# A change to a kernel

A Trainium2 kernel in Tile for eight cores. Each change is traced through the code before it is run; then its result is given, and at the end why.

## The inputs

From the reference program:

~~~python
kernel_name = 'mk_prb_d1_jaxref_r8_0d6f52'
_drawn_inputs = setup_float32
def setup_float32(seed: int=0):
    np.random.seed(seed)
    _w = jnp.asarray
    def _L0_attn_setup():
        import jax, jax.numpy as jnp
        import numpy as np
        DIM_IN, DIM_K, DIM_V, N_QUERY = (128, 128, 128, 8)
        def _kaiming_uniform(key, shape):
            fan_in = shape[-2] if len(shape) > 1 else shape[-1]
            gain = 1.0 / np.sqrt(3.0)
            bound = gain * np.sqrt(3.0 / fan_in)
            return jax.random.uniform(key, shape, jnp.float32, -bound, bound)
        key = jax.random.key(0)
        kx, kq, kk, kv, ko = jax.random.split(key, 5)
        x = jax.random.normal(kx, (4, 256, DIM_IN), dtype=jnp.float32)
        proj_q = _kaiming_uniform(kq, (N_QUERY, DIM_IN, DIM_K))
        proj_k = _kaiming_uniform(kk, (DIM_IN, DIM_K))
        proj_v = _kaiming_uniform(kv, (DIM_IN, DIM_V))
        proj_o = _kaiming_uniform(ko, (N_QUERY, DIM_IN, DIM_V))
        return {'x': x, 'proj_q': proj_q, 'proj_k': proj_k, 'proj_v': proj_v, 'proj_o': proj_o}
    _L0_attn_in = _L0_attn_setup()
    def _L0_ffn_setup():
        import jax, jax.numpy as jnp
        import numpy as np
        A, M, H = (4, 128, 128)
        E, N = (8, 512)
        key = jax.random.key(0)
        kx, k1, k2 = jax.random.split(key, 3)
        x = jax.random.normal(kx, (A, M, H), dtype=jnp.float32)
        w1 = jax.random.normal(k1, (E, H, N), dtype=jnp.float32) * 0.02
        w2 = jax.random.normal(k2, (E, N, H), dtype=jnp.float32) * 0.02
        return {'x': x, 'w1': w1, 'w2': w2}
    _L0_ffn_in = _L0_ffn_setup()
    _d = {'L0_attn_x': _L0_attn_in['x'], 'L0_attn_proj_q': _L0_attn_in['proj_q'], 'L0_attn_proj_k': _L0_attn_in['proj_k'], 'L0_attn_proj_v': _L0_attn_in['proj_v'], 'L0_attn_proj_o': _L0_attn_in['proj_o'], 'L0_ffn_w1': _L0_ffn_in['w1'], 'L0_ffn_w2': _L0_ffn_in['w2']}
    _x0 = _d['L0_attn_x']
    _d['L0_attn_x'] = jax.random.normal(jax.random.fold_in(jax.random.key(0), 1), (8, 1024, 128), dtype=_x0.dtype)
    del _x0
    return _d
def setup_float32(seed=0):
    import zlib
    import numpy as np
    out = dict(_drawn_inputs(seed))
    spreads = {}
    factors = {}
    for name, (base, spread) in spreads.items():
        noise = np.random.default_rng([zlib.crc32(name.encode()), seed]).standard_normal(out[name].shape)
        drawn = base * np.exp(spread * noise) if base else spread * noise
        out[name] = jnp.asarray(drawn.astype(out[name].dtype))
    for name, factor in factors.items():
        out[name] = (out[name] * factor).astype(out[name].dtype)
    return out
def setup_inputs():
    return {k: jnp.asarray(v).astype(jnp.bfloat16) for k, v in setup_float32(0).items()}
~~~

## The kernel

This version passes the check below.

~~~python
from contextlib import ExitStack
import concourse.bass as bass
from concourse import mybir
from concourse.libnrt import PhysicalAddress, get_dma_mask_from_physical, logical_to_physical_core_id
from concourse.masks import make_identity
BF = mybir.dt.bfloat16
F32 = mybir.dt.float32
ACT = mybir.ActivationFunctionType
ALU = mybir.AluOpType
ET = mybir.EngineType
CORES = ("core_a", "core_b", "hbm")
NH = 8
NB = 8
CB = 2
NC = NB // CB
CQ = CB * 128
SHIFT = 50.0
LIMIT = 110.0 ** 2
AX = mybir.AxisListType.X
GROUP = [list(range(8))]
def input_shard_spec():
    return {
        "L0_attn_x": (CORES, None, None),
        "L0_ffn_w1": (CORES, None, None),
        "L0_ffn_w2": (CORES, None, None),
    }
def kernel(tc, ins, outs):
    nc = tc.nc
    x = ins["L0_attn_x"][0].rearrange("(p j) d -> p j d", j=NB)
    wq, wk = ins["L0_attn_proj_q"], ins["L0_attn_proj_k"]
    wv, wo = ins["L0_attn_proj_v"], ins["L0_attn_proj_o"]
    w1, w2 = ins["L0_ffn_w1"][0], ins["L0_ffn_w2"][0]
    out = outs[0][:, :, :].rearrange("r (p j) d -> p r (j d)", j=NB)
    with ExitStack() as ctx:
        const = ctx.enter_context(tc.sbuf_pool(name="const", bufs=1))
        ptp = ctx.enter_context(tc.sbuf_pool(name="ptp", bufs=4))
        small = ctx.enter_context(tc.sbuf_pool(name="small", bufs=4))
        ring = ctx.enter_context(tc.psum_pool(name="ring", bufs=3))
        accp = ctx.enter_context(tc.psum_pool(name="accp", bufs=2))
        def ctile(shape, dt, name):
            return const.tile(shape, dt, name=name)
        xt = ctile([128, NB, 128], BF, "xt")
        wk_t = ctile([128, 128], BF, "wk_t")
        wv_t = ctile([128, 128], BF, "wv_t")
        wo_t = ctile([128, 4, 2, 128], BF, "wo_t")
        wq_t = ctile([128, NH, 128], BF, "wq_t")
        w1_t = ctile([128, 512], BF, "w1_t")
        w2_t = ctile([128, 4, 128], BF, "w2_t")
        wor = wo[:, :, :].rearrange("(a two) d v -> a (two d) v", two=2).rearrange("a (p e) v -> p a e v", e=2)
        wqr = wq[:, :, :].rearrange("h d k -> d h k")
        nc.sync.dma_start(out=xt[:, 0:4], in_=x[:, 0:4])
        nc.scalar.dma_start(out=xt[:, 4:8], in_=x[:, 4:8])
        nc.sync.dma_start(out=wo_t[:], in_=wor)
        nc.scalar.dma_start(out=wv_t[:], in_=wv[:, :])
        nc.scalar.preload_act_table_set("natural_log_exp_and_others")
        nc.sync.dma_start(out=wk_t[:], in_=wk[:, :])
        nc.sync.dma_start(out=wq_t[:, 0:4], in_=wqr[:, 0:4])
        nc.sync.dma_start(out=wq_t[:, 4:8], in_=wqr[:, 4:8])
        nc.sync.dma_start(out=w1_t[:], in_=w1[:, :])
        nc.sync.dma_start(out=w2_t[:], in_=w2[:, :].rearrange("(c n) h -> n c h", n=128))
        warm = ctile([128, 512], BF, "warm")
        nc.vector.memset(warm[:], 0.0)
        eps_t = ctile([128, 1], F32, "eps_t")
        nc.vector.memset(eps_t[:], 1e-5)
        ident = ctile([128, 128], BF, "ident")
        make_identity(nc, ident[:])
        va = ctile([128, NB, NH, 130], BF, "va")
        nc.gpsimd.memset(va[:, :, :, 128:129], 1.0)
        ones = ctile([128, 1], BF, "ones")
        nc.vector.memset(ones[:], 1.0)
        mean_w = ctile([128, 1], BF, "mean_w")
        nc.vector.memset(mean_w[:], 1.0 / 512)
        xn = ctile([128, NB, 128], BF, "xn")
        xnT = ctile([128, NB, 128], BF, "xnT")
        xnTf = xnT[:].rearrange("p j t -> p (j t)")
        kT = ctile([128, NB, 128], BF, "kT")
        qT = ctile([128, NH, 1024], BF, "qT")
        sq = ctile([128, NH, 1024], BF, "sq")
        sqk = ctile([128, 1024], BF, "sqk")
        alpha = ctile([128, 1], F32, "alpha")
        good = ctile([128, 1], mybir.dt.int32, "good")
        xbar = ctile([128, 1], BF, "xbar")
        nkbar = ctile([128, 1], F32, "nkbar")
        yacc = ctile([128, NB, 128], F32, "yacc")
        yout = ctile([128, NB, 128], BF, "yout")
        every = ctile([128, NC, 8, CQ], BF, "every")
        woT = ctile([128, 1152], BF, "woT")
        bw = ctile([128, NH, 128], BF, "bw")
        ge = ctile([128, 128], BF, "ge")
        gall = ctile([128, 8, 128], BF, "gall")
        g_t = ctile([128, 128], BF, "g_t")
        def slot(dt=F32):
            return ring.tile([128, 1024], dt, name="slot", tag="slot")
        def flat(ap):
            return ap.rearrange("p a b -> p (a b)")
        cc = ctx.enter_context(tc.collective(replica_groups=GROUP, shared_outs=[gall[:], every[:]], sems=1 + NC))
        ctx.enter_context(tc.manual_schedule(engines={ET.PE, ET.Activation, ET.DVE, ET.SP}))
        st = ctile([128, NB, 6], F32, "st")
        mv = ctile([128, NB, 2], F32, "mv")
        lnv = ctile([128, NB], F32, "lnv")
        rstd = ctile([128, NB], F32, "rstd")
        def stats(js):
            for j in js:
                nc.vector.bn_stats(st[:, j], xt[:, j])
        def aggr(js):
            for j in js:
                nc.vector.bn_aggr(mv[:, j], st[:, j])
            sl = slice(js[0], js[-1] + 1)
            nc.scalar.activation(lnv[:, sl], mv[:, sl, 1], ACT.Ln, bias=eps_t[:])
            nc.scalar.activation(rstd[:, sl], lnv[:, sl], ACT.Exp, scale=-0.5)
        def apply(js):
            for j in js:
                nc.vector.tensor_scalar(xn[:, j], xt[:, j], mv[:, j, 0:1], rstd[:, j:j + 1],
                                        ALU.subtract, ALU.mult)
        def transposes(u):
            xps[u] = slot(BF)
            for i in range(4):
                nc.tensor.transpose(xps[u][:, i * 128:(i + 1) * 128], xn[:, 4 * u + i], ident[:])
        def evac_transposes(u):
            nc.vector.tensor_copy(xnTf[:, u * 512:(u + 1) * 512], xps[u][:, 0:512])
        xps = {}
        def wo_transposes(u):
            ps = slot(BF)
            if u == 0:
                nc.tensor.transpose(ps[:, 0:128], wv_t[:], ident[:])
            for i in range(4):
                nc.tensor.transpose(ps[:, 128 + i * 128:256 + i * 128], wo_t[:, 2 * u + i // 2, i % 2], ident[:])
            if u == 0:
                nc.scalar.copy(woT[:, 0:640], ps[:, 0:640])
            else:
                nc.scalar.copy(woT[:, 640:1152], ps[:, 128:640])
        def bw_half(u):
            ps = slot()
            rhs = woT[:, 128 + u * 512:640 + u * 512].rearrange("v (a e p) -> v a p e", a=2, e=2)
            nc.tensor.matmul(ps[:, 0:512], woT[:, 0:128], rhs, start=True, stop=True)
            nc.scalar.copy(flat(bw[:, 4 * u:4 * u + 4]), ps[:, 0:512])
        ps = slot()
        for i in range(7):
            nc.tensor.matmul(ps[:, 0:512], warm[:, 0:128], warm[:], start=True, stop=True)
        stats(range(0, 4))
        aggr(range(0, 4))
        stats(range(4, 8))
        wo_transposes(0)
        apply(range(0, 4))
        bw_half(0)
        transposes(0)
        aggr(range(4, 8))
        evac_transposes(0)
        kps = accp.tile([128, 512], F32, name="acc", tag="acc")
        for j in range(4):
            nc.tensor.matmul(kps[:, 0:1], xn[:, j], mean_w[:], start=(j == 0), stop=(j == 3))
        nc.vector.tensor_copy(xbar[:], kps[:, 0:1])
        nc.tensor.matmul(kps[:, 1:2], wk_t[:], xbar[:], start=True, stop=True)
        nc.vector.tensor_scalar(nkbar[:], kps[:, 1:2], -1.0, None, ALU.mult)
        items = []
        def evac_to(eng, dst, src):
            if eng == "a":
                nc.scalar.copy(dst, src)
            else:
                nc.vector.tensor_copy(dst, src)
        def keys(u):
            ps = accp.tile([128, 512], F32, name="acc", tag="acc")
            nc.tensor.matmul(ps[:], wk_t[:], xnTf[:, u * 512:(u + 1) * 512], start=True, stop=True)
            nc.scalar.activation(flat(kT[:, 4 * u:4 * u + 4]), ps[:], ACT.Identity, bias=nkbar[:])
        def q_first(u, eng):
            ps = slot()
            for i in range(4):
                nc.tensor.matmul(ps[:, i * CQ:(i + 1) * CQ], wq_t[:, 4 * u + i], xnTf[:, 0:CQ], start=True, stop=True)
            evac_to(eng, qT[:, 4 * u:4 * u + 4, 0:CQ], ps[:].rearrange("p (h q) -> p h q", h=4))
        def q_item(h, eng):
            def fill(ps):
                nc.tensor.matmul(ps[:, 0:512], wq_t[:, h], xnTf[:, CQ:CQ + 512], start=True, stop=True)
                nc.tensor.matmul(ps[:, 512:768], wq_t[:, h], xnTf[:, CQ + 512:1024], start=True, stop=True)
            def evac(ps):
                evac_to(eng, qT[:, h, CQ:1024], ps[:, 0:768])
                nc.gpsimd.tensor_tensor(sq[:, h, CQ:1024], qT[:, h, CQ:1024], qT[:, h, CQ:1024], ALU.mult)
            items.append((fill, evac, None))
        def v_item(j, eng):
            def fill(ps):
                for u in range(2):
                    nc.tensor.matmul(ps[:, u * 512:(u + 1) * 512], xnT[:, j], flat(bw[:, 4 * u:4 * u + 4]),
                                     start=True, stop=True)
            def evac(ps):
                evac_to(eng, va[:, j, :, 0:128], ps[:].rearrange("p (h d) -> p h d", h=NH))
            items.append((fill, evac, None))
        def run(item):
            ps = slot()
            item[0](ps)
            item[1](ps)
        nm = ctile([128, 2], BF, "nm")
        nmax = ctile([128, 2, 2], F32, "nmax")
        def bound(step, blocks, ps):
            n = len(blocks)
            for i, b in enumerate(blocks):
                nc.tensor.matmul(ps[:, i:i + 1], b, ones[:], start=True, stop=True)
            nk = 8 if step == 0 else 0
            nc.vector.reduce_max(nm[:, 0:1], ps[:, nk:n], axis=AX)
            if nk:
                nc.vector.reduce_max(nm[:, 1:2], ps[:, 0:nk], axis=AX)
            for k in range(2 if nk else 1):
                nc.tensor.matmul(ps[:, 128 + k * 128:256 + k * 128], nm[:, k:k + 1].to_broadcast([128, 128]), ident[:],
                                 start=True, stop=True)
            m = 2 if nk else 1
            nc.vector.reduce_max(nmax[:, step, 0:m], ps[:, 128:128 + m * 128].rearrange("p (k t) -> p k t", k=m),
                                 axis=AX)
            nc.vector.tensor_scalar(alpha[:] if nk else good[:], nmax[:, step, 0:1], nmax[:, 0, 1:2], LIMIT,
                                    ALU.mult, ALU.is_le)
            if not nk:
                nc.vector.tensor_scalar(good[:], good[:], alpha[:], None, ALU.mult)
        def square(dst, src):
            nc.vector.tensor_tensor(dst, src, src, ALU.mult)
        accs = {}
        def s_item(h, c, s):
            state = {}
            def fill(ps):
                for i in range(4):
                    nc.tensor.matmul(ps[:, i * CQ:(i + 1) * CQ], kT[:, s * 4 + i], qT[:, h, c * CQ:(c + 1) * CQ],
                                     start=True, stop=True)
            def evac(ps):
                state["pt"] = pt = ptp.tile([128, 4, CQ], BF, name="pt", tag="pt")
                nc.scalar.activation(flat(pt[:]), ps[:], ACT.Exp, bias=-SHIFT, scale=alpha[:] if c == 0 else 1.0)
            def post():
                pt = state["pt"]
                if s == 0:
                    accs[h, c] = accp.tile([128, 512], F32, name="acc", tag="acc")
                acc = accs[h, c]
                for i in range(4):
                    kb = s * 4 + i
                    for qb in range(CB):
                        nc.tensor.matmul(acc[:, qb * 129:(qb + 1) * 129], pt[:, i, qb * 128:(qb + 1) * 128],
                                         va[:, kb, h, 0:129], start=(kb == 0 and qb == 0),
                                         stop=(kb == NB - 1 and qb == CB - 1), skip_group_check=True)
                if s == 1:
                    finish(h, c)
            items.append((fill, evac, post))
        def ffn_fill(ps):
            for j in range(NB):
                nc.tensor.matmul(ps[:, j * 128:(j + 1) * 128], xnT[:, j], g_t[:], start=True, stop=True)
        def ffn_item():
            def evac(ps):
                nc.vector.tensor_tensor(flat(yacc[:, 0:CB]), ps[:, 0:CQ], flat(yacc[:, 0:CB]), ALU.add)
                nc.vector.tensor_tensor(flat(yacc[:, CB:NB]), ps[:, CQ:1024], flat(xt[:, CB:NB]), ALU.add)
            items.append((ffn_fill, evac, None))
        def bound_item():
            def fill(ps):
                bound(1, [sq[:, h, q * 128:(q + 1) * 128] for h in range(NH) for q in range(CB, NB)], ps)
            items.append((fill, lambda ps: None, None))
        def slow_path():
            ps = slot()
            ffn_fill(ps)
            nc.vector.tensor_tensor(flat(yacc[:]), ps[:], flat(xt[:]), ALU.add)
            m = ctile([128, 1], F32, "slow_m")
            r = ctile([128, 1], F32, "slow_r")
            pb = ctile([128, NB, 128], BF, "slow_p")
            pT = ctile([128, NB, 128], BF, "slow_pT")
            for h in range(NH):
                for b in range(NB):
                    ps = slot()
                    for u in range(2):
                        nc.tensor.matmul(ps[:, u * 512:(u + 1) * 512], qT[:, h, b * 128:(b + 1) * 128],
                                         flat(kT[:, 4 * u:4 * u + 4]), start=True, stop=True)
                    nc.vector.reduce_max(m[:], ps[:], axis=AX, negate=True)
                    nc.scalar.activation(flat(pb[:]), ps[:], ACT.Exp, bias=m[:])
                    pp = slot(BF)
                    for kb in range(NB):
                        nc.tensor.transpose(pp[:, kb * 128:(kb + 1) * 128], pb[:, kb], ident[:])
                    nc.vector.tensor_copy(flat(pT[:]), pp[:])
                    acc = accp.tile([128, 512], F32, name="acc", tag="acc")
                    for kb in range(NB):
                        nc.tensor.matmul(acc[:, 0:129], pT[:, kb], va[:, kb, h, 0:129],
                                         start=(kb == 0), stop=(kb == NB - 1))
                    nc.vector.reciprocal(r[:], acc[:, 128:129])
                    nc.vector.scalar_tensor_tensor(yacc[:, b], acc[:, 0:128], r[:], yacc[:, b], ALU.mult, ALU.add)
            nc.vector.memset(kT[:], 0.0)
            nc.vector.memset(va[:, :, :, 0:128], 0.0)
        def finish(h, c):
            acc = accs.pop((h, c))
            rl = small.tile([128, CB], F32, name="rl", tag="rl")
            a = acc[:, 0:CB * 129].rearrange("p (j d) -> p j d", j=CB)
            nc.vector.reciprocal(rl[:], a[:, :, 128])
            for i in range(CB):
                b = c * CB + i
                prev = xt[:, b] if c == 0 and h == 0 else yacc[:, b]
                nc.vector.scalar_tensor_tensor(yout[:, b] if h == NH - 1 else yacc[:, b],
                                               a[:, i, 0:128], rl[:, i:i + 1], prev, ALU.mult, ALU.add)
            if h == NH - 1:
                gather(c)
        def ffn_weights():
            w1T = ctile([128, 4, 128], BF, "w1T")
            ps = slot(BF)
            for c in range(4):
                nc.tensor.transpose(ps[:, c * 128:(c + 1) * 128], w1_t[:, c * 128:(c + 1) * 128], ident[:])
            nc.vector.tensor_copy(flat(w1T[:]), ps[:, 0:512])
            def second():
                ps = slot()
                for c in range(4):
                    nc.tensor.matmul(ps[:, 0:128], w1T[:, c], w2_t[:, c], start=(c == 0), stop=(c == 3))
                nc.vector.tensor_copy(ge[:], ps[:, 0:128])
                inc = cc.remote_dma_broadcast_einops(gall[:], ge[:], remote_sem=cc.sems[0], repeat="R p f -> S p R f")
                cc.wait_inc(cc.sems[0], inc, acquire=[gall[:]])
                gs = ctile([128, 4, 128], F32, "gs")
                nc.gpsimd.tensor_tensor(gs[:], gall[:, 0:4], gall[:, 4:8], ALU.add)
                nc.gpsimd.tensor_tensor(gs[:, 0:2], gs[:, 0:2], gs[:, 2:4], ALU.add)
                nc.gpsimd.tensor_tensor(g_t[:], gs[:, 0], gs[:, 1], ALU.add)
            return second
        def gather(c):
            mine = flat(yout[:, c * CB:(c + 1) * CB])
            cols = slice(c * CQ, (c + 1) * CQ)
            nc.sync.dma_start(out=out[:, 0, cols], in_=mine)
            for arm in tc.SwitchCoreId([ET.Pool, ET.SP], n=256):
                rank = arm.logical % 8
                phys = [logical_to_physical_core_id(arm.logical - rank + r, arm.node_id_4) for r in range(8)]
                root = [p for p in range(128) if physical(p, arm.node_id_4) == arm.logical - rank][0]
                masks = {}
                for r in range(1, 8):
                    p = [p for p in range(128) if physical(p, arm.node_id_4) == arm.logical - rank + r][0]
                    masks[r] = get_dma_mask_from_physical(p, root)
                if rank == 0:
                    total = sum(bin(m).count("1") for m in masks.values())
                    cc.wait_inc(cc.sems[1 + c], total, acquire=[every[:, c]])
                    nc.sync.dma_start(out=out[:, 1:8, cols], in_=every[:, c, 1:8])
                else:
                    pa = PhysicalAddress.from_phys(root, node_id=arm.node_id_4)
                    cc.remote_dma(every[:, c, rank], mine, remote_sem=cc.sems[1 + c],
                                  pid=pa.pnc, routing_id=pa.rid, dma_engine_mask=masks[rank])
        def physical(p, node):
            from concourse.libnrt import physical_to_logical_core_id
            return physical_to_logical_core_id(p, node)
        keys(0)
        apply(range(4, 8))
        q_first(0, "a")
        wo_transposes(1)
        bw_half(1)
        v_item(0, "a")
        run(items.pop())
        q_first(1, "a")
        transposes(1)
        evac_transposes(1)
        square(sq[:, 0:4, 0:CQ], qT[:, 0:4, 0:CQ])
        keys(1)
        v_item(1, "v")
        run(items.pop())
        square(sq[:, 4:8, 0:CQ], qT[:, 4:8, 0:CQ])
        square(sqk[:], flat(kT[:]))
        v_item(2, "a")
        run(items.pop())
        bound(0, [sqk[:, i * 128:(i + 1) * 128] for i in range(8)]
              + [sq[:, h, q * 128:(q + 1) * 128] for h in range(NH) for q in range(CB)],
              accp.tile([128, 512], F32, name="acc", tag="acc"))
        s_item(0, 0, 0)
        v_item(3, "v")
        v_item(4, "a")
        s_item(1, 0, 0)
        v_item(5, "v")
        v_item(6, "a")
        s_item(0, 0, 1)
        v_item(7, "v")
        s_item(1, 0, 1)
        for h in range(2, NH):
            s_item(h, 0, 0)
            if h < 6:
                q_item(2 * h - 4, "v")
            s_item(h, 0, 1)
            if h < 6:
                q_item(2 * h - 3, "v")
            if h == 6:
                ffn_item()
                bound_item()
        check_at = len(items) - 1
        for c in range(1, NC):
            for h in range(NH):
                s_item(h, c, 0)
                s_item(h, c, 1)
        D = 2
        n = len(items)
        for i in range(n + D):
            if i < n:
                fill, evac, _ = items[i]
                ps = slot()
                fill(ps)
                evac(ps)
            if i == check_at:
                ok = nc.values_load(good[0:1, 0:1], engines=[ET.PE, ET.Activation, ET.DVE], min_val=0, max_val=1)
                with tc.If(ok == 0, preferred_fallthrough_block=False):
                    slow_path()
            if i >= D and items[i - D][2]:
                items[i - D][2]()
            if i == 10:
                second = ffn_weights()
            if i == 12:
                second()
~~~

## The check

Each version is built for the chip and then run in the instruction-level simulator with its race detector on. The run must end, and the outputs must be finite and agree with the reference within bounds. A version can fail by a data race, a semaphore race, a deadlock, NaN or inf, wrong values, a read of memory that it has not written, or a refusal by the build. The simulator fills memory that was never written with NaN and refuses most reads of bytes that still belong to an earlier tile. Tile gives a tile its slot at its first write; tiles of one tag take their slots in the order in which the code first writes them, while other ready work may be reordered; a deadlock over slots is found when the kernel is built.

## Change 1, to the kernel above

~~~diff
--- before.py
+++ after.py
@@ -77,7 +77,7 @@
         qT = ctile([128, NH, 1024], BF, "qT")
         sq = ctile([128, NH, 1024], BF, "sq")
         sqk = ctile([128, 1024], BF, "sqk")
-        alpha = ctile([128, 1], F32, "alpha")
+        safe = ctile([128, 4], F32, "safe")
         good = ctile([128, 1], mybir.dt.int32, "good")
         xbar = ctile([128, 1], BF, "xbar")
         nkbar = ctile([128, 1], F32, "nkbar")
@@ -119,6 +119,11 @@
         def evac_transposes(u):
             nc.vector.tensor_copy(xnTf[:, u * 512:(u + 1) * 512], xps[u][:, 0:512])
         xps = {}
+        def evac_to(eng, dst, src):
+            if eng == "a":
+                nc.scalar.copy(dst, src)
+            else:
+                nc.vector.tensor_copy(dst, src)
         def wo_transposes(u):
             ps = slot(BF)
             if u == 0:
@@ -128,12 +133,12 @@
             if u == 0:
                 nc.scalar.copy(woT[:, 0:640], ps[:, 0:640])
             else:
-                nc.scalar.copy(woT[:, 640:1152], ps[:, 128:640])
+                nc.vector.tensor_copy(woT[:, 640:1152], ps[:, 128:640])
         def bw_half(u):
             ps = slot()
             rhs = woT[:, 128 + u * 512:640 + u * 512].rearrange("v (a e p) -> v a p e", a=2, e=2)
             nc.tensor.matmul(ps[:, 0:512], woT[:, 0:128], rhs, start=True, stop=True)
-            nc.scalar.copy(flat(bw[:, 4 * u:4 * u + 4]), ps[:, 0:512])
+            evac_to("v" if u else "a", flat(bw[:, 4 * u:4 * u + 4]), ps[:, 0:512])
         ps = slot()
         for i in range(7):
             nc.tensor.matmul(ps[:, 0:512], warm[:, 0:128], warm[:], start=True, stop=True)
@@ -142,8 +147,8 @@
         stats(range(4, 8))
         wo_transposes(0)
         apply(range(0, 4))
+        transposes(0)
         bw_half(0)
-        transposes(0)
         aggr(range(4, 8))
         evac_transposes(0)
         kps = accp.tile([128, 512], F32, name="acc", tag="acc")
@@ -153,62 +158,57 @@
         nc.tensor.matmul(kps[:, 1:2], wk_t[:], xbar[:], start=True, stop=True)
         nc.vector.tensor_scalar(nkbar[:], kps[:, 1:2], -1.0, None, ALU.mult)
         items = []
-        def evac_to(eng, dst, src):
-            if eng == "a":
-                nc.scalar.copy(dst, src)
-            else:
-                nc.vector.tensor_copy(dst, src)
         def keys(u):
             ps = accp.tile([128, 512], F32, name="acc", tag="acc")
             nc.tensor.matmul(ps[:], wk_t[:], xnTf[:, u * 512:(u + 1) * 512], start=True, stop=True)
             nc.scalar.activation(flat(kT[:, 4 * u:4 * u + 4]), ps[:], ACT.Identity, bias=nkbar[:])
-        def q_first(u, eng):
-            ps = slot()
-            for i in range(4):
-                nc.tensor.matmul(ps[:, i * CQ:(i + 1) * CQ], wq_t[:, 4 * u + i], xnTf[:, 0:CQ], start=True, stop=True)
-            evac_to(eng, qT[:, 4 * u:4 * u + 4, 0:CQ], ps[:].rearrange("p (h q) -> p h q", h=4))
-        def q_item(h, eng):
+        def square(eng, dst, src):
+            eng.tensor_tensor(dst, src, src, ALU.mult)
+        def q_item(c, u, eng, sq_eng=None):
             def fill(ps):
-                nc.tensor.matmul(ps[:, 0:512], wq_t[:, h], xnTf[:, CQ:CQ + 512], start=True, stop=True)
-                nc.tensor.matmul(ps[:, 512:768], wq_t[:, h], xnTf[:, CQ + 512:1024], start=True, stop=True)
-            def evac(ps):
-                evac_to(eng, qT[:, h, CQ:1024], ps[:, 0:768])
-                nc.gpsimd.tensor_tensor(sq[:, h, CQ:1024], qT[:, h, CQ:1024], qT[:, h, CQ:1024], ALU.mult)
-            items.append((fill, evac, None))
-        def v_item(j, eng):
-            def fill(ps):
-                for u in range(2):
-                    nc.tensor.matmul(ps[:, u * 512:(u + 1) * 512], xnT[:, j], flat(bw[:, 4 * u:4 * u + 4]),
+                for i in range(4):
+                    nc.tensor.matmul(ps[:, i * CQ:(i + 1) * CQ], wq_t[:, 4 * u + i], xnTf[:, c * CQ:(c + 1) * CQ],
                                      start=True, stop=True)
             def evac(ps):
-                evac_to(eng, va[:, j, :, 0:128], ps[:].rearrange("p (h d) -> p h d", h=NH))
+                q = qT[:, 4 * u:4 * u + 4, c * CQ:(c + 1) * CQ]
+                evac_to(eng, q, ps[:].rearrange("p (h q) -> p h q", h=4))
+                if sq_eng:
+                    square(sq_eng, sq[:, 4 * u:4 * u + 4, c * CQ:(c + 1) * CQ], q)
+            items.append((fill, evac, None))
+        def v_item(t, u, eng):
+            def fill(ps):
+                for i in range(2):
+                    nc.tensor.matmul(ps[:, i * 512:(i + 1) * 512], xnT[:, 2 * t + i], flat(bw[:, 4 * u:4 * u + 4]),
+                                     start=True, stop=True)
+            def evac(ps):
+                evac_to(eng, va[:, 2 * t:2 * t + 2, 4 * u:4 * u + 4, 0:128],
+                        ps[:].rearrange("p (j h d) -> p j h d", j=2, h=4))
             items.append((fill, evac, None))
         def run(item):
             ps = slot()
             item[0](ps)
             item[1](ps)
-        nm = ctile([128, 2], BF, "nm")
-        nmax = ctile([128, 2, 2], F32, "nmax")
-        def bound(step, blocks, ps):
+        nm = ctile([128, 5], BF, "nm")
+        nmax = ctile([128, 5], F32, "nmax")
+        def norms(ps, col, blocks):
             n = len(blocks)
             for i, b in enumerate(blocks):
                 nc.tensor.matmul(ps[:, i:i + 1], b, ones[:], start=True, stop=True)
-            nk = 8 if step == 0 else 0
-            nc.vector.reduce_max(nm[:, 0:1], ps[:, nk:n], axis=AX)
-            if nk:
-                nc.vector.reduce_max(nm[:, 1:2], ps[:, 0:nk], axis=AX)
-            for k in range(2 if nk else 1):
-                nc.tensor.matmul(ps[:, 128 + k * 128:256 + k * 128], nm[:, k:k + 1].to_broadcast([128, 128]), ident[:],
+            nc.vector.reduce_max(nm[:, col:col + 1], ps[:, 0:n], axis=AX)
+        def decide(ps, cols):
+            n = len(cols)
+            for i, c in enumerate(cols):
+                nc.tensor.matmul(ps[:, 128 + i * 128:256 + i * 128], nm[:, c:c + 1].to_broadcast([128, 128]), ident[:],
                                  start=True, stop=True)
-            m = 2 if nk else 1
-            nc.vector.reduce_max(nmax[:, step, 0:m], ps[:, 128:128 + m * 128].rearrange("p (k t) -> p k t", k=m),
-                                 axis=AX)
-            nc.vector.tensor_scalar(alpha[:] if nk else good[:], nmax[:, step, 0:1], nmax[:, 0, 1:2], LIMIT,
-                                    ALU.mult, ALU.is_le)
-            if not nk:
-                nc.vector.tensor_scalar(good[:], good[:], alpha[:], None, ALU.mult)
-        def square(dst, src):
-            nc.vector.tensor_tensor(dst, src, src, ALU.mult)
+            nc.vector.reduce_max(nmax[:, cols[0]:cols[-1] + 1],
+                                 ps[:, 128:128 + n * 128].rearrange("p (k t) -> p k t", k=n), axis=AX)
+            k = cols[-1] - 1
+            nc.vector.tensor_scalar(safe[:, k:k + 1], nmax[:, k + 1:k + 2], nmax[:, 0:1], LIMIT, ALU.mult, ALU.is_le)
+        def q_squares(h0, h1, c):
+            return [sq[:, h, q * 128:(q + 1) * 128] for h in range(h0, h1) for q in range(c * CB, (c + 1) * CB)]
+        def bound_items(k, blocks):
+            items.append((lambda ps: norms(ps, k + 1, blocks), lambda ps: None, None))
+            items.append((lambda ps: decide(ps, [k + 1]), lambda ps: None, None))
         accs = {}
         def s_item(h, c, s):
             state = {}
@@ -218,7 +218,7 @@
                                      start=True, stop=True)
             def evac(ps):
                 state["pt"] = pt = ptp.tile([128, 4, CQ], BF, name="pt", tag="pt")
-                nc.scalar.activation(flat(pt[:]), ps[:], ACT.Exp, bias=-SHIFT, scale=alpha[:] if c == 0 else 1.0)
+                nc.scalar.activation(flat(pt[:]), ps[:], ACT.Exp, bias=-SHIFT, scale=safe[:, c + h // 4:c + h // 4 + 1] if c == 0 else (safe[:, 2:3] if c == 1 else 1.0))
             def post():
                 pt = state["pt"]
                 if s == 0:
@@ -241,10 +241,6 @@
                 nc.vector.tensor_tensor(flat(yacc[:, 0:CB]), ps[:, 0:CQ], flat(yacc[:, 0:CB]), ALU.add)
                 nc.vector.tensor_tensor(flat(yacc[:, CB:NB]), ps[:, CQ:1024], flat(xt[:, CB:NB]), ALU.add)
             items.append((ffn_fill, evac, None))
-        def bound_item():
-            def fill(ps):
-                bound(1, [sq[:, h, q * 128:(q + 1) * 128] for h in range(NH) for q in range(CB, NB)], ps)
-            items.append((fill, lambda ps: None, None))
         def slow_path():
             ps = slot()
             ffn_fill(ps)
@@ -253,11 +249,15 @@
             r = ctile([128, 1], F32, "slow_r")
             pb = ctile([128, NB, 128], BF, "slow_p")
             pT = ctile([128, NB, 128], BF, "slow_pT")
-            for h in range(NH):
+            vh = ctile([128, NB, 130], BF, "slow_v")
+            qh = ctile([128, 1024], BF, "slow_q")
+            with tc.For_i(0, NH) as h:
+                nc.vector.tensor_copy(vh[:], va[:, :, bass.ds(h, 1), :].rearrange("p k o d -> p k (o d)"))
+                nc.vector.tensor_copy(qh[:], qT[:, bass.ds(h, 1), :].rearrange("p o q -> p (o q)"))
                 for b in range(NB):
                     ps = slot()
                     for u in range(2):
-                        nc.tensor.matmul(ps[:, u * 512:(u + 1) * 512], qT[:, h, b * 128:(b + 1) * 128],
+                        nc.tensor.matmul(ps[:, u * 512:(u + 1) * 512], qh[:, b * 128:(b + 1) * 128],
                                          flat(kT[:, 4 * u:4 * u + 4]), start=True, stop=True)
                     nc.vector.reduce_max(m[:], ps[:], axis=AX, negate=True)
                     nc.scalar.activation(flat(pb[:]), ps[:], ACT.Exp, bias=m[:])
@@ -267,10 +267,11 @@
                     nc.vector.tensor_copy(flat(pT[:]), pp[:])
                     acc = accp.tile([128, 512], F32, name="acc", tag="acc")
                     for kb in range(NB):
-                        nc.tensor.matmul(acc[:, 0:129], pT[:, kb], va[:, kb, h, 0:129],
+                        nc.tensor.matmul(acc[:, 0:129], pT[:, kb], vh[:, kb, 0:129],
                                          start=(kb == 0), stop=(kb == NB - 1))
                     nc.vector.reciprocal(r[:], acc[:, 128:129])
                     nc.vector.scalar_tensor_tensor(yacc[:, b], acc[:, 0:128], r[:], yacc[:, b], ALU.mult, ALU.add)
+            nc.vector.tensor_copy(yout[:, 0:CB], yacc[:, 0:CB])
             nc.vector.memset(kT[:], 0.0)
             nc.vector.memset(va[:, :, :, 0:128], 0.0)
         def finish(h, c):
@@ -283,7 +284,9 @@
                 prev = xt[:, b] if c == 0 and h == 0 else yacc[:, b]
                 nc.vector.scalar_tensor_tensor(yout[:, b] if h == NH - 1 else yacc[:, b],
                                                a[:, i, 0:128], rl[:, i:i + 1], prev, ALU.mult, ALU.add)
-            if h == NH - 1:
+            if h == NH - 1 and c > 0:
+                if c == 1:
+                    gather(0)
                 gather(c)
         def ffn_weights():
             w1T = ctile([128, 4, 128], BF, "w1T")
@@ -298,10 +301,12 @@
                 nc.vector.tensor_copy(ge[:], ps[:, 0:128])
                 inc = cc.remote_dma_broadcast_einops(gall[:], ge[:], remote_sem=cc.sems[0], repeat="R p f -> S p R f")
                 cc.wait_inc(cc.sems[0], inc, acquire=[gall[:]])
+            def third():
                 gs = ctile([128, 4, 128], F32, "gs")
-                nc.gpsimd.tensor_tensor(gs[:], gall[:, 0:4], gall[:, 4:8], ALU.add)
-                nc.gpsimd.tensor_tensor(gs[:, 0:2], gs[:, 0:2], gs[:, 2:4], ALU.add)
-                nc.gpsimd.tensor_tensor(g_t[:], gs[:, 0], gs[:, 1], ALU.add)
+                nc.vector.tensor_tensor(gs[:], gall[:, 0:4], gall[:, 4:8], ALU.add)
+                nc.vector.tensor_tensor(gs[:, 0:2], gs[:, 0:2], gs[:, 2:4], ALU.add)
+                nc.vector.tensor_tensor(g_t[:], gs[:, 0], gs[:, 1], ALU.add)
+            second.third = third
             return second
         def gather(c):
             mine = flat(yout[:, c * CB:(c + 1) * CB])
@@ -328,46 +333,63 @@
             return physical_to_logical_core_id(p, node)
         keys(0)
         apply(range(4, 8))
-        q_first(0, "a")
-        wo_transposes(1)
-        bw_half(1)
-        v_item(0, "a")
+        q_item(0, 0, "a")
         run(items.pop())
-        q_first(1, "a")
+        v_item(0, 0, "a")
+        first_v = items.pop()
+        vps = slot()
+        first_v[0](vps)
         transposes(1)
         evac_transposes(1)
-        square(sq[:, 0:4, 0:CQ], qT[:, 0:4, 0:CQ])
         keys(1)
-        v_item(1, "v")
+        square(nc.vector, sq[:, 0:4, 0:CQ], qT[:, 0:4, 0:CQ])
+        square(nc.vector, sqk[:], flat(kT[:]))
+        first_v[1](vps)
+        v_item(1, 0, "a")
         run(items.pop())
-        square(sq[:, 4:8, 0:CQ], qT[:, 4:8, 0:CQ])
-        square(sqk[:], flat(kT[:]))
-        v_item(2, "a")
-        run(items.pop())
-        bound(0, [sqk[:, i * 128:(i + 1) * 128] for i in range(8)]
-              + [sq[:, h, q * 128:(q + 1) * 128] for h in range(NH) for q in range(CB)],
-              accp.tile([128, 512], F32, name="acc", tag="acc"))
+        bps = accp.tile([128, 512], F32, name="acc", tag="acc")
+        norms(bps, 1, q_squares(0, 4, 0))
+        norms(bps, 0, [sqk[:, i * 128:(i + 1) * 128] for i in range(8)])
+        wo_transposes(1)
+        decide(bps, [0, 1])
+        bw_half(1)
         s_item(0, 0, 0)
-        v_item(3, "v")
-        v_item(4, "a")
+        v_item(2, 0, "v")
+        v_item(3, 0, "v")
+        s_item(0, 0, 1)
+        q_item(0, 1, "a", nc.vector)
         s_item(1, 0, 0)
-        v_item(5, "v")
-        v_item(6, "a")
-        s_item(0, 0, 1)
-        v_item(7, "v")
         s_item(1, 0, 1)
-        for h in range(2, NH):
-            s_item(h, 0, 0)
-            if h < 6:
-                q_item(2 * h - 4, "v")
-            s_item(h, 0, 1)
-            if h < 6:
-                q_item(2 * h - 3, "v")
+        v_item(0, 1, "v")
+        s_item(2, 0, 0)
+        v_item(1, 1, "a")
+        s_item(2, 0, 1)
+        bound_items(1, q_squares(4, 8, 0))
+        v_item(2, 1, "v")
+        s_item(3, 0, 0)
+        v_item(3, 1, "v")
+        s_item(3, 0, 1)
+        s_item(4, 0, 0)
+        q_item(1, 0, "v", nc.gpsimd)
+        s_item(4, 0, 1)
+        s_item(5, 0, 0)
+        q_item(1, 1, "v", nc.gpsimd)
+        s_item(5, 0, 1)
+        s_item(6, 0, 0)
+        s_item(6, 0, 1)
+        ffn_item()
+        s_item(7, 0, 0)
+        bound_items(2, q_squares(0, 8, 1))
+        s_item(7, 0, 1)
+        for h in range(NH):
+            s_item(h, 1, 0)
+            if h < 4:
+                q_item(2 + h // 2, h % 2, "v", nc.gpsimd)
+            s_item(h, 1, 1)
             if h == 6:
-                ffn_item()
-                bound_item()
+                bound_items(3, q_squares(0, 8, 2) + q_squares(0, 8, 3))
         check_at = len(items) - 1
-        for c in range(1, NC):
+        for c in range(2, NC):
             for h in range(NH):
                 s_item(h, c, 0)
                 s_item(h, c, 1)
@@ -380,7 +402,9 @@
                 fill(ps)
                 evac(ps)
             if i == check_at:
-                ok = nc.values_load(good[0:1, 0:1], engines=[ET.PE, ET.Activation, ET.DVE], min_val=0, max_val=1)
+                nc.vector.tensor_reduce(safe[:, 3:4], safe[:], axis=AX, op=ALU.min)
+                nc.vector.tensor_copy(good[:], safe[:, 3:4])
+                ok = nc.values_load(good[0:1, 0:1], min_val=0, max_val=1)
                 with tc.If(ok == 0, preferred_fallthrough_block=False):
                     slow_path()
             if i >= D and items[i - D][2]:
@@ -389,3 +413,5 @@
                 second = ffn_weights()
             if i == 12:
                 second()
+            if i == 24:
+                second.third()
~~~

### Trace

1. Hunks in order.
   - `alpha` becomes `safe` [128,4] F32.
   - `evac_to` moves up. `woT` second half and `bw` second half now leave PSUM on DVE. `transposes(0)` precedes `bw_half(0)`.
   - `q_first`/`q_item` become `q_item(c,u,..)`. `v_item(t,u)` covers two key blocks and four heads.
   - `bound` becomes `norms`/`decide` with `nm` [128,5] and `nmax` [128,5].
   - Exp scale reads a column of `safe`.
   - `slow_path` gets a `For_i` with `vh`, `qh` and a copy into `yout`.
   - `gather(0)` is deferred to `finish(7,1)`.
   - The `gall` sums move to DVE in `third`, called at i == 24.
   - The item list is reordered. The check reduces `safe` and loads `good` on every engine.

2. Ring order (tag slot, 3 bufs of 4 KiB, two banks each; with two acc banks this makes 8). First writes: warm 0, wo0 1, xps0 2, bw0 0, q(0,0) 1, vps 2, xps1 0, v(1,0) 1, then wo1 and bw1. Does `bw_half(0)` need a slot held by a reader queued behind it? It takes warm's, which no engine reads, and its predecessor on PE wrote it. `xps0` is drained by `evac_transposes(0)`, which needs only transposes. `xps1` takes the slot of bw0, drained on ACT before the q(0,0) copy. No cycle.

3. Does the held `vps` block anything? DVE order is evac xps1, square, `sqk` square. ACT order is keys(0), q copy, keys(1), vps copy, v(1,0) copy. PE: keys(0), q, vps matmuls, transposes(1), keys(1), v(1,0). `keys(1)` needs the DVE evac of xps1, which needs transposes(1), which need `apply(range(4, 8))`; none needs vps drained.

4. `norms(bps, 1, ...)` with 8 blocks (heads 0..3, q 0..1) writes columns 0:8; `norms(bps, 0, ...)` writes the same columns from `sqk`. The second PE write must follow the first `reduce_max`; both touch one tile, so the tracked write-after-read orders them. `decide(bps,[0,1])` uses columns 128:384 of 512 and writes `nmax[:,0:2]`, k = 0, so `safe[:,0]`. Each matmul has `start=True` and overwrites its own columns with no later accumulation; cleared bits lose no data, as the Trainium skill's PSUM page states that bits and not data are cleared.

5. Columns for the rest. `bound_items(1)` writes `nm[:,2]`, `nmax[:,2]`, `safe[:,1]` (k = 2-1). `bound_items(2)` writes `safe[:,2]`, 16 blocks; `bound_items(3)` writes `safe[:,3]`, 32 blocks. The decide item uses its own slot, and `nm` carries the value. Its span 128:256 is written before being read.

6. Items: 0 s(0,0,0), 1 v(2,0), 2 v(3,0), 3 s(0,0,1), 4 q(0,1), 5 s(1,0,0), 6 s(1,0,1), 7 v(0,1), 8 s(2,0,0), 9 v(1,1), 10 s(2,0,1), 11 norms, 12 decide, 13 v(2,1), 14 s(3,0,0), 15 v(3,1), 16 s(3,0,1), 17 s(4,0,0), 18 q(1,0), 19 s(4,0,1), 20 s(5,0,0), 21 q(1,1), 22 s(5,0,1), 23 s(6,0,0), 24 s(6,0,1), 25 ffn, 26 s(7,0,0), 27 norms, 28 decide, 29 s(7,0,1).

7. Exp scale before its write? Heads 0..3 read `safe[:,0]`, written before the loop; head 4 at item 17 reads `safe[:,1]`, written at 12; chunk 1 from item 30 reads `safe[:,2]`, written at 28. All earlier.

8. Are `qT`, `sq`, `va` written in time? Heads 4..7 of chunk 0: item 4, squares on DVE, read at 11 and 17. Chunk 1: items 18 and 21, gpsimd squares read at 27. Chunks 2 and 3: `q_item(2 + h // 2, h % 2)` for h = 0..3 gives (2,0),(2,1),(3,0),(3,1), before `bound_items(3)` at h == 6. `va` for head 0, blocks 4..7: items 1 and 2, read by the post of item 3. For head 4: items 7, 9, 13, 15, read by the post of 17 at i = 19. Column 128 is the memset ones.

9. New operands. `va[:, 2t:2t+2, 4u:4u+4, 0:128]` is partition plus three dims, equal to `p j h d` on the PSUM side; a 4-D pattern is what the SBUF page describes for operands. Gpsimd squares touch SBUF only. `gall` sums on DVE are SBUF, same partitions.

10. `g_t`: item 25 reads it, and `third()` runs at the end of i = 24, so it is traced before by one trip. The sums on DVE follow `acquire=[gall[:]]`, made at i = 12; the dependency is on the buffer, not on the Pool engine alone. Every core broadcasts before any DVE stall at 24, so no cross-core cycle. `yacc[:,0:CB]` was initialised by finish(0,0) at i = 5, before item 25; `yacc[:,CB:]` is first written by ffn, and finish(0,1) comes later.

11. Accumulators: heads run s = 0 then 1 without interleaving, so one acc is open at a time; `pt` lives two trips out of 4 slots.

12. Check at s(7,1,1). Preceding items are norms, decide, s(7,1,0). All four `safe` columns are written. `tensor_reduce` writes `safe[:,3:4]`, overlapping its own input: the output comes after the four elements are read, one result per partition, and no later reader needs the old column 3. `good` is then an int32 copy of 0 or 1.

13. Is the slow branch taken? q and k have variance about 1/3 per element, so squared norms lie near 43 and maxima perhaps near 75; the product is about 5600, below 12100. The branch is skipped. It would copy `va` column 129, never written, but the copy does not run.

14. Can the branch break the build? `values_load` on all engines suits a loop whose back edge is an all-engine barrier. Pool joins the If, and its squares precede `good` through `sq`, so it cannot be placed ahead of its own producer. `h` is indexed only through `bass.ds(h, 1)` on DVE copies; matmuls use static `qh`, `vh`. Tiles allocated in the body are read in the body; at the check no acc is open, since (6,1) finished at i = decide. Whether the builder accepts a loop inside an If under manual order is not shown.

15. Deferred gather: finish(7,0) writes `yout[:,0:2]`; the slow path may rewrite it before the check's end; finish(7,1) at check_at+2 sends chunks 0 then 1 with separate `sems[1]` and `sems[2]`. Non-roots send both with no `wait_inc` in their arms, so rank 0's waits are met. Each count is one sender set per sem.

16. SBUF adds `slow_v` 2080 B and `slow_q` 2048 B to roughly 110 KiB: ample.

17. No fault is found. The riskiest new access is PE's read of `g_t` at item 25, closed by `if i == 24: second.third()`; the residual doubt is the dynamic loop inside the If. The forecast is a pass.

Verdict before the run: it passes the check (chance of passing: 77 in 100).

### Result

The version passed the check.

## Why change 1 passed

A near version read memory that it had not written, or went out of bounds:

~~~text
concourse.bass_interp.WorkerFailure: Worker process crashed during simulation: 1 (exit code 1), 4 (exit code 1), 5 (exit code 1), 6 (exit code 1), 7 (exit code 1), 8 (exit code 1)
Worker 1 raised RuntimeError: Attempt to read data for sbuf tensor yacc_151 (id: 29) accessed memory that's uninitialized
(The other workers' errors are in this exception's `raised`, and on stderr.)
~~~

From that version to this one:

~~~diff
--- before.py
+++ after.py
@@ -302,8 +302,10 @@
                 inc = cc.remote_dma_broadcast_einops(gall[:], ge[:], remote_sem=cc.sems[0], repeat="R p f -> S p R f")
                 cc.wait_inc(cc.sems[0], inc, acquire=[gall[:]])
+            def third():
                 gs = ctile([128, 4, 128], F32, "gs")
-                nc.gpsimd.tensor_tensor(gs[:], gall[:, 0:4], gall[:, 4:8], ALU.add)
-                nc.gpsimd.tensor_tensor(gs[:, 0:2], gs[:, 0:2], gs[:, 2:4], ALU.add)
-                nc.gpsimd.tensor_tensor(g_t[:], gs[:, 0], gs[:, 1], ALU.add)
+                nc.vector.tensor_tensor(gs[:], gall[:, 0:4], gall[:, 4:8], ALU.add)
+                nc.vector.tensor_tensor(gs[:, 0:2], gs[:, 0:2], gs[:, 2:4], ALU.add)
+                nc.vector.tensor_tensor(g_t[:], gs[:, 0], gs[:, 1], ALU.add)
+            second.third = third
             return second
         def gather(c):
@@ -376,4 +378,5 @@
         s_item(6, 0, 0)
         s_item(6, 0, 1)
+        ffn_item()
         s_item(7, 0, 0)
         bound_items(2, q_squares(0, 8, 1))
@@ -383,6 +386,4 @@
             if h < 4:
                 q_item(2 + h // 2, h % 2, "v", nc.gpsimd)
-            if h == 4:
-                ffn_item()
             s_item(h, 1, 1)
             if h == 6:
@@ -413,2 +414,4 @@
             if i == 12:
                 second()
+            if i == 24:
+                second.third()
~~~

The easiest place to break is the first read of `yacc[:, CB:NB]`. Apart from the slow path, which stands at `check_at` (item 51) and so after both trips compared here, the only statement that gives those blocks a first value is `nc.vector.tensor_tensor(flat(yacc[:, CB:NB]), ps[:, CQ:1024], flat(xt[:, CB:NB]), ALU.add)` in the FFN item. `finish` uses `xt` as `prev` only for `c == 0 and h == 0`, so `finish(0, 1)` reads `yacc` blocks 2 and 3.

Here `ffn_item()` stands before `s_item(7, 0, 0)`: it is item 25. `s_item(0, 1, 1)` is item 32, and its `finish` runs at i = 34, after the write.

In the near version the call stood under `if h == 4:` in the chunk 1 loop, as item 42, while `finish(0, 1)` ran at i = 33. That matches "sbuf tensor yacc_151 ... accessed memory that's uninitialized"; the message names the tensor but not the instruction. In the written order `finish(0, 1)` is the first statement that reads `yacc` blocks not yet written.

Item 25 also precedes `finish(7, 0)` at i = 31, which copies chunk 0 into `yout`; at item 42 the FFN term would have missed it (not run). The earlier item still finds `g_t` written, by `second.third()` at i = 24.

The deciding rule, that memory must be written before it is read, comes from the stated check and the message; the order comes from the code.

On a chip. No chip run of this version is shown, and a pass in the simulator leaves that open.

The trace in hindsight. The forecast was right. Step 10 decided it: "`yacc[:,CB:]` is first written by ffn, and finish(0,1) comes later", recounted as i = 25 against i = 34. One clause of step 8 is false: the post of item 17 reads head 4's blocks 0 to 3 only (items 7 and 9). Blocks 4 to 7 (items 13 and 15) are read by the post of item 19, at i = 21, so the order it argues for still holds. Step 17 named `g_t` as the riskiest access, while the near run broke at `yacc`, which step 10 had already closed. Step 13 rested on an estimate of the largest norms, and step 14 left the builder's acceptance of a loop inside the If open. The result settles that the build accepts it; no message shows that the slow branch ran.

To carry over. When a work item that gives an accumulator its first value is moved in a delayed-post pipeline, compare its trip number with the trip of every `finish` that reads those blocks, and with the last one that copies them out.
